# A change to a kernel

A Trainium2 kernel in raw Bass. Each change is traced through the code before it is run; then its result is given, and at the end why.

## The inputs

From the reference program:

~~~python
kernel_name = 'mk_rec_standalone_d1_rec_r8_6bdfae'
_drawn_inputs = setup_inputs
def setup_inputs(seed: int=0):
    np.random.seed(seed)
    _w = jnp.asarray
    def _rec_inputs():
        import jax
        import jax.numpy as jnp
        _rk = jax.random.key(seed)
        r_M = -0.00340659 + 1.00146 * jax.random.normal(jax.random.fold_in(_rk, 1), (512, 512), jnp.float32)
        r_mask = jax.random.bernoulli(jax.random.fold_in(_rk, 2), 0.8999, (1, 512, 6250))
        return (r_M, r_mask)
    r_M, r_mask = _rec_inputs()
    def _L0_rec_setup():
        import jax, jax.numpy as jnp
        import numpy as np
        HEADS = 8
        DIM_HEADS = 64
        LN_EPS = 1e-05
        def layer_norm(x):
            mu = jnp.mean(x, axis=-1, keepdims=True)
            var = jnp.var(x, axis=-1, keepdims=True)
            return (x - mu) / jnp.sqrt(var + LN_EPS)
        key = jax.random.key(seed)
        ks = jax.random.split(key, 12)
        e, n, M_dim, d = (256, 6250, 512, 256)
        inner = HEADS * DIM_HEADS
        s = lambda fan: 1.0 / np.sqrt(fan)
        return {'M': jax.random.normal(ks[0], (e, M_dim), jnp.float32), 'x': jax.random.normal(ks[1], (n, d), jnp.float32), 'mask': jax.random.bernoulli(ks[2], 0.9, (1, e, n)), 'Wq': jax.random.normal(ks[3], (inner, M_dim), jnp.float32) * s(M_dim), 'Wkv': jax.random.normal(ks[4], (2 * inner, d), jnp.float32) * s(d), 'bkv': jax.random.normal(ks[5], (2 * inner,), jnp.float32) * 0.01, 'Wo': jax.random.normal(ks[6], (M_dim, inner), jnp.float32) * s(inner), 'bo': jax.random.normal(ks[7], (M_dim,), jnp.float32) * 0.01, 'W1': jax.random.normal(ks[8], (4 * M_dim, M_dim), jnp.float32) * s(M_dim), 'b1': jax.random.normal(ks[9], (4 * M_dim,), jnp.float32) * 0.01, 'W2': jax.random.normal(ks[10], (M_dim, 4 * M_dim), jnp.float32) * s(4 * M_dim), 'b2': jax.random.normal(ks[11], (M_dim,), jnp.float32) * 0.01}
    _L0_rec_all = _L0_rec_setup()
    _L0_rec_in = {k: v for k, v in _L0_rec_all.items() if k in ('x', 'Wq', 'Wkv', 'bkv', 'Wo', 'bo', 'W1', 'b1', 'W2', 'b2')}
    del _L0_rec_all
    return {'r_M': r_M, 'r_mask': r_mask, 'L0_rec_x': _L0_rec_in['x'], 'L0_rec_Wq': _L0_rec_in['Wq'], 'L0_rec_Wkv': _L0_rec_in['Wkv'], 'L0_rec_bkv': _L0_rec_in['bkv'], 'L0_rec_Wo': _L0_rec_in['Wo'], 'L0_rec_bo': _L0_rec_in['bo'], 'L0_rec_W1': _L0_rec_in['W1'], 'L0_rec_b1': _L0_rec_in['b1'], 'L0_rec_W2': _L0_rec_in['W2'], 'L0_rec_b2': _L0_rec_in['b2']}
def setup_inputs(seed=0):
    import zlib
    import numpy as np
    out = dict(_drawn_inputs(seed))
    spreads = {}
    factors = {'L0_rec_bkv': 5.271, 'L0_rec_bo': 5.614, 'L0_rec_b1': 8.0, 'L0_rec_b2': 6.723}
    for name, (base, spread) in spreads.items():
        noise = np.random.default_rng([zlib.crc32(name.encode()), seed]).standard_normal(out[name].shape)
        drawn = base * np.exp(spread * noise) if base else spread * noise
        out[name] = jnp.asarray(drawn.astype(out[name].dtype))
    for name, factor in factors.items():
        out[name] = (out[name] * factor).astype(out[name].dtype)
    return out
~~~

## The kernel

This version passes the check below. Parts that the changes do not touch are left out, as marked.

~~~python
import math
from contextlib import ExitStack
import concourse.bass as bass
from concourse import mybir
from concourse.alu_op_type import AluOpType as ALU
ACT = mybir.ActivationFunctionType
F32 = mybir.dt.float32
F32R = mybir.dt.float32r
BF16 = mybir.dt.bfloat16
U8 = mybir.dt.uint8
P = 128
E = 512
N = 6250
D = 256
DM = 512
INNER = 512
HEADS = 8
DH = 64
FF = 2048
QT = E // P
PAIRS = HEADS // 2
U = 2 * QT
KT = 7
CHUNK = KT * P
CHUNKS = -(-N // CHUNK)
NPAD = CHUNKS * CHUNK
HALF = CHUNK // 2
TV = 2 * KT
FT = FF // P
DC = D // P
MC = DM // P
BIG = 2.0 ** 100
EPS = 1e-5
SCALE = DH ** -0.5
TERMS = ((0, 0), (0, 1), (1, 0))
RING = 3
TWICE = 3
KEYS_RING = 1
QUAD = 4
LANES = P // QUAD
PAIR_LANDED = 16 * QUAD * QUAD
ROUNDS = (
    ('S E0 E1 W0 W1 W2 W3 X M1 R0 I0',
     'S E0 V1 E1 Z K H L X B1',
     'S E0 E1 F W4 W5 W6 C A X M0 Q',
     'S E0 E1 V2 X B0'),
    ('S E0 E1 W0 W1 W2 W3 X M1',
     'S E0 V3 E1 Z K H L X B1',
     'S E0 E1 F W4 W5 W6 C A X M0',
     'S E0 E1 V4 X B0 I1'),
    ('S E0 V5 E1 W0 W1 X M1',
     'S E0 V6 E1 Z K H J0 L X B1',
     'S E0 E1 F W2 W3 W4 A X R1 M0',
     'S E0 E1 W5 W6 C X B0 J1'),
    ('S E0 E1 W0 W1 W2 W3 X M1',
     'S E0 E1 Z F K H L A X B1',
     'S E0 E1 W4 W5 W6 C X M0',
     'S E0 E1 N0 X B0'),
)
LAST = (
    ('S E0 V5 E1 W0 W1 X M1',
     'S E0 V6 E1 Z K H L X B1',
     'S E0 E1 F W2 W3 W4 A i0 X I2 M0',
     'S E0 E1 W5 v0 W6 d0 X D0 B0'),
    ('S E0 E1 W0 W1 W2 W3 i0 X M1',
     'S E0 E1 Z v0 W4 W5 W6 d0 X D0 B1 O0',
     'S E0 E1 w0 i1 X M0',
     'S E0 E1 w1 v1 X B0'),
)
FIRST = (
    ('S U2 E0 E1 X M1 R0',
     'S E0 E1 Z K H L X B1',
     'S U3 E0 E1 U4 X M0 Q',
     'S U5 E0 E1 U6 X B0'),
    ('S U7 V0 E0 V1 E1 X M1',
     'S E0 E1 Z K H L X B1',
     'S V2 E0 V3 E1 X M0',
     'S E0 V4 E1 X B0'),
)
def chunk_schedule(first, last):
    out = []
    for p in range(PAIRS):
        for t in range(QT):
            table = FIRST if first and p < len(FIRST) else LAST if last and p >= PAIRS - len(LAST) else ROUNDS
            for word in table[p % len(table)][t].split():
                kind, i = word[0], int(word[1:] or 0)
                step = (kind, p, i)
                if kind == "S":
                    step = (kind, p, t)
                elif kind == "E":
                    step = (kind, p, (t, i))
                elif kind == "X":
                    step = (kind, p, t - 1) if t else (kind, p - 1, QT - 1)
                elif kind == "V":
                    step = (kind, 0, i)
                elif kind == "N":
                    if last:
                        continue
                    step = ("V", 1, i)
                elif kind == "U":
                    step = (kind, 0, i)
                elif kind in "WC":
                    step = (kind, p - 2, i)
                elif kind == "w":
                    step = (kind, p - 1, i)
                elif kind in "ivdD":
                    step = (kind, p - 2 + i, (0, 1))
                elif kind in "FA":
                    step = (kind, p - 3, i)
                elif kind in "KHL":
                    step = (kind, p + 1, i)
                elif kind in "MB":
                    step = (kind, p - i, i)
                elif kind == "Z":
                    step = (kind, p - 1, i)
                if first and step[1] < 0 or last and (kind in "JRQ" or step[1] == PAIRS) or not last and kind in "IO":
                    continue
                out.append(step)
    if last:
        a, b = PAIRS - 2, PAIRS - 1
        out.extend([("X", b, 3), ("M", b, 1), ("d", a, (0, 1)), ("B", b, 1), ("D", a, (0, 1)), ("Z", b, 0), ("O", b, 1), ("I", b, 3)])
        out.extend([*(("Y", 0, t) for t in range(QT)), ("i", b, 0), ("v", b, 0), ("w", b, 0), ("d", b, (0,)), ("D", b, (0,))])
        out.extend([*(("Y", 1, t) for t in range(QT)), ("c", 0, 0), ("c", 1, 0), ("c", 2, 0), ("Y", 2, 0), ("Y", 2, 1), ("w", b, 1)])
        out.extend([("l", 0, 0), ("s", 0, 0), ("l", 1, 0), ("d", b, (1,)), ("s", 1, 0), ("D", b, (1,)), ("e", 0, 0), ("m", 0, 0)])
        out.extend([("m", 1, 0), ("Y", 2, 2), ("Y", 2, 3), ("l", 2, 0), ("s", 2, 0), ("e", 1, 0), ("l", 3, 0), ("s", 3, 0), ("e", 2, 0)])
        out.extend([("u", 0, 0), ("u", 1, 0), ("r", 0, 0), ("r", 1, 0), ("m", 2, 0), ("m", 3, 0), ("u", 0, 1), ("u", 1, 1)])
        out.extend([("r", 2, 0), ("r", 3, 0)])
    return out
def build(nc, x, mask, mt, mn, wq, wk, wv, bk, bv, wo, bo, w1, b1, w2, b2, out):
    with ExitStack() as ctx:
        def sb(name, shape, dt, where=ctx):
            return where.enter_context(nc.sbuf_tensor(name, shape, dt))
        def psum(name, shape):
            return ctx.enter_context(nc.psum_tensor(name, shape, F32))
        def sem(name):
            return ctx.enter_context(nc.semaphore(name))
        slot = psum("slot", [P, RING, 2, 512])
        tail = psum("tail", [P, 2, 512])
        tp, outT = tail[:, 0], tail[:, 1]
        ident = sb("ident", [P, P], F32)
        q2 = [sb("q2_hi", [P, PAIRS, E], F32R), sb("q2_lo", [P, PAIRS, E], F32R)]
        acc = sb("acc", [P, PAIRS, QT, P], F32)
        bk_sb = sb("bk_sb", [P, PAIRS], F32)
        bv_sb = sb("bv_sb", [P, PAIRS], F32)
        b1_sb = sb("b1_sb", [P, FT], F32)
        negmax_old = sb("negmax_old", [P, PAIRS, U], F32)
        negmax = sb("negmax", [P, PAIRS, U], F32)
        drop = sb("drop", [P, PAIRS, U], F32)
        alpha = sb("alpha", [P, PAIRS, U], F32)
        psumrow = sb("psumrow", [P, PAIRS, U], F32)
        total = sb("total", [P, PAIRS, U], F32)
        inv = sb("inv", [P, PAIRS, U], F32)
        minus_half = sb("minus_half", [P, 1], F32)
        att = ctx.enter_context(ExitStack())
        wk2 = [sb("wk_hi", [P, DC, INNER], F32R, att), sb("wk_lo", [P, DC, INNER], F32R, att)]
        wv2 = [sb("wv_hi", [P, DC, INNER], F32R, att), sb("wv_lo", [P, DC, INNER], F32R, att)]
        x2 = [sb("x_hi", [P, DC, CHUNK], F32R, att), sb("x_lo", [P, DC, CHUNK], F32R, att)]
        k_raw = sb("k_raw", [P, CHUNK], F32, att)
        kst = [sb("k_hi", [P, 2, CHUNK], F32R, att), sb("k_lo", [P, 2, CHUNK], F32R, att)]
        lower = sb("lower", [P, QT, CHUNK], BF16, att)
        x_raw = sb("x_raw", [P, DC, HALF], F32, att)
        mask_raw = sb("mask_raw", [P, QT, CHUNK], U8, att)
        val = sb("val", [P, KT + TWICE, INNER], F32, att)
        outT_sb = sb("outT_sb", [P, E], F32, att)
        late = att.enter_context(ExitStack())
        x_late = sb("x_late", [P, DC, HALF], F32, late)
        late.close()
        prob = sb("prob", [P, 2, 2, CHUNK], F32, att)
        st = sb("st", [P, 2, QUAD, 2 * KT, 2 * LANES], F32, att)
        moved = att.enter_context(ExitStack())
        pt = sb("pt", [P, 4, QUAD, 2 * KT, 2 * LANES], F32, moved)
        moved.close()
        pre = att.enter_context(ExitStack())
        mt_raw = sb("mt_raw", [P, MC, E], F32, pre)
        wq_raw0 = sb("wq_raw0", [P, MC, P], F32, pre)
        wq_raw = sb("wq_raw", [P, MC, INNER - P], F32, pre)
        wk_raw0 = sb("wk_raw0", [P, DC, P], F32, pre)
        wk_raw = sb("wk_raw", [P, DC, INNER - P], F32, pre)
        wv_raw = sb("wv_raw", [P, DC, INNER], F32, pre)
        wq0 = [sb("wq0_hi", [P, MC, P], F32R, pre), sb("wq0_lo", [P, MC, P], F32R, pre)]
        mt2 = [sb("mt_hi", [P, MC, E], F32R, pre), sb("mt_lo", [P, MC, E], F32R, pre)]
        wq2 = [sb("wq_hi", [P, MC, INNER - P], F32R, pre), sb("wq_lo", [P, MC, INNER - P], F32R, pre)]
        pre.close()
        width = (("wk", DC * INNER * 2 * 4), ("wv", DC * INNER * 2 * 4), ("x2", DC * CHUNK * 2 * 4), ("k_raw", CHUNK * 4),
                 ("kst", 2 * CHUNK * 2 * 4), ("lower", QT * CHUNK * 2), ("x_raw", DC * HALF * 4), ("mask", QT * CHUNK),
                 ("val", (KT + TWICE) * INNER * 4), ("outT", E * 4), ("prob", 4 * CHUNK * 4), ("st0", QUAD * TV * 2 * LANES * 4),
                 ("st1", QUAD * TV * 2 * LANES * 4), ("pt", 0))
        at, start = {}, 0
        for name, size in width:
            at[name], start = start, start + size
        att.close()
        taken = [0]
        def late(name, shape, dt):
            taken[0] += 4 * math.prod(shape[1:])
            return sb(name, shape, dt)
        def up_to(place):
            if at[place] > taken[0]:
                sb(f"kept_{place}", [P, at[place] - taken[0]], U8)
            taken[0] = at[place]
        with ExitStack() as same:
            wo_raw = sb("wo_raw", [P, PAIRS, DM], F32, same)
        wo_lo = late("wo_lo", [P, PAIRS, DM], F32R)
        ao2 = [late("ao_hi", [P, PAIRS, E], F32R), late("ao_lo", [P, PAIRS, E], F32R)]
        wo2 = [late("wo_hi", [P, PAIRS, DM], F32R), wo_lo]
        w1_raw = late("w1_raw", [P, 2, MC, P], F32)
        w2_raw = late("w2_raw", [P, 2, DM], F32)
        b2_sb = late("b2_sb", [P, DM], F32)
        up_to("x_raw")
        m_res = late("m_res", [P, QT, DM], F32)
        invT_sb = late("invT_sb", [P, E], F32)
        bo_sb = late("bo_sb", [P, DM], F32)
        up_to("prob")
        w12 = [late("w1_hi", [P, 2, MC, P], F32R), late("w1_lo", [P, 2, MC, P], F32R)]
        w2_hi = late("w2_hi", [P, 2, DM], F32R)
        stats = late("stats", [P, QT, 6], F32)
        meanvar = late("meanvar", [P, QT, 2], F32)
        var_eps = late("var_eps", [P, QT], F32)
        rstd = late("rstd", [P, QT], F32)
        shift = late("shift", [P, QT], F32)
        up_to("st0")
        hid = late("hid", [P, 2, E], F32)
        hid2 = [late("hid_hi", [P, 2, E], F32R), late("hid_lo", [P, 2, E], F32R)]
        up_to("st1")
        hid2_end = [late("hid_end_hi", [P, E], F32R), late("hid_end_lo", [P, E], F32R)]
        w22_end = [late("w2_end_hi", [P, DM], F32R), late("w2_end_lo", [P, DM], F32R)]
        up_to("pt")
        norm = late("norm", [P, QT, DM], F32)
        mT2 = [late("mT_hi", [P, MC, E], F32R), late("mT_lo", [P, MC, E], F32R)]
        w22 = [w2_hi, late("w2_lo", [P, 2, DM], F32R)]
        wv_in = sem("wv_in")
        mt_in, wq_in, wk_in, x0_in = [[sem(f"{name}_in{i}") for i in range(2)] for name in ("mt", "wq", "wk", "x0")]
        x_in, mask_in, bk_in, bias_in = sem("x_in"), sem("mask_in"), sem("bk_in"), sem("bias_in")
        wo_in, mres_in = sem("wo_in"), sem("mres_in")
        w1_in, w2_in = [sem("w1_in0"), sem("w1_in1")], [sem("w2_in0"), sem("w2_in1")]
        out_done = sem("out_done")
        zeroed, ident_ready = sem("zeroed"), sem("ident_ready")
        mt_hi, wq_hi, wk_hi, wv_hi = sem("mt_hi_s"), sem("wq_hi_s"), sem("wk_hi_s"), sem("wv_hi_s")
        mt_lo, wq_lo, wk_lo, wv_lo = sem("mt_lo_s"), sem("wq_lo_s"), sem("wk_lo_s"), sem("wv_lo_s")
        xhi_ready, xlo_ready = sem("xhi_ready"), sem("xlo_ready")
        filled = [sem(f"filled{j}") for j in range(RING)]
        drained = [sem(f"drained{j}") for j in range(RING)]
        q_filled, q_copied = sem("q_filled"), sem("q_copied")
        qhi_done, qlo_done, khi_done = sem("qhi_done"), sem("qlo_done"), sem("khi_done")
        k0_hi, klo_done = sem("k0_hi"), sem("klo_done")
        lower_ready = sem("lower_ready")
        exp_done = sem("exp_done")
        xposed = sem("xposed")
        landed = [sem(f"landed{b}") for b in range(4)]
        v_filled, v_copied = sem("v_filled"), sem("v_copied")
        f_filled, acc_added = sem("f_filled"), sem("acc_added")
        pv_done = sem("pv_done")
        outT_copied = sem("outT_copied")
        acc_scaled = sem("acc_scaled")
        drop_ready, alpha_ready = sem("drop_ready"), sem("alpha_ready")
        total_scaled, stats_kept = sem("total_scaled"), sem("stats_kept")
        inv_ready, stayed = sem("inv_ready"), sem("stayed")
        aohi, aolo = sem("aohi_s"), sem("aolo_s")
        wohi, wolo, mres_ready = sem("wohi_s"), sem("wolo_s"), sem("mres_ready")
        proj_done, m_ready, ln_step, mres2 = sem("proj_done"), sem("m_ready"), sem("ln_step"), sem("mres2")
        mT_filled, mThi, mTlo = sem("mT_filled"), sem("mThi_s"), sem("mTlo_s")
        w1hi, w1lo, w2hi, w2lo = sem("w1hi_s"), sem("w1lo_s"), sem("w2hi_s"), sem("w2lo_s")
        hid_filled, hidhi, hid_f32, hidlo = sem("hid_filled"), sem("hidhi_s"), sem("hid_f32"), sem("hidlo_s")
        shift_ready, var_kept = sem("shift_ready"), sem("var_kept")
        var_ready, rstd_ready = sem("var_ready"), sem("rstd_ready")
        invT_filled, invT_copied, half_done, half_scaled = sem("invT_filled"), sem("invT_copied"), sem("half_done"), sem("half_scaled")
        down_done, z_ready = sem("down_done"), sem("z_ready")
        def in_register(eng, value):
            return value if isinstance(value, int) else eng.to_reg(value)
        def rows(half):
            return slice(DH * half, DH * half + DH)
        def x_taken(c):
            return 2 * c + 2
        def val_at(kt, parity):
            return kt if kt < TWICE and parity else TWICE + kt
        first_q = slot[:, 1, 0]
        def q_bank(p):
            return tp if p == 2 else outT
        def v_in_outT(c, p, i):
            return isinstance(c, int) and c == 0 and p == 0 and i in (1, 3)
        def pair_no(c, p):
            return c * PAIRS + p
        def is_past(n, bound):
            return not isinstance(n, int) or n >= bound
        def unit_use(c, p, t, h):
            at = 2 * t + h + (1 if t >= 2 else 0)
            before = 3 * pair_no(c, p) + at // RING + (1 if at % RING == 0 else 0)
            if isinstance(c, int) and c == CHUNKS - 1 and p == PAIRS - 1 and t >= 2 and at % RING == KEYS_RING:
                before -= 1
            return at % RING, before
        def keys_use(n):
            return 3 * (n - 1) + 1
        def move_buf(p, g):
            return 2 * (p % 2) + g
        def moved_in_place(c, p):
            return c == CHUNKS - 1 and p == PAIRS - 1
        def turns(c, p):
            return ((1, 2), (3,)) if moved_in_place(c, p) else ((0, 1, 2), (3,))
        def landed_by(c, p):
            return PAIR_LANDED * moves(c, p) - (16 * QUAD if moved_in_place(c, p) else 0)
        def moves(c, p):
            return 2 * c + p // 2 + 1
        def chunks(eng, body):
            for c in range(CHUNKS):
                body(c, chunk_schedule(c == 0, c == CHUNKS - 1), c % 2)
        def hidden_tiles(eng, body):
            for j in range(2):
                body(0, j)
            with eng.Fori(2, FT - 3, 2) as i:
                for j in range(2):
                    body(i, j)
            for j in range(2):
                body(FT - 2, j)
        def is_last(n):
            return isinstance(n, int) and n == FT - 1
        def hid_split(n, j, part):
            return hid2_end[part][:] if is_last(n) else hid2[part][:, j]
        def w2_split(n, j, part):
            return w22_end[part][:] if is_last(n) else w22[part][:, j]
        def per_head(stat, p):
            v = stat[:, p, :].rearrange("p (h t) -> p t h", h=2)
            return v.unsqueeze(3).to_broadcast([P, QT, 2, DH])
        def head(p, h):
            start = P * (p % PAIRS) + DH * h
            return slice(start, start + DH)
        def m_bank(t):
            bank = (outT, slot[:, 2, 1], tp, outT)[t]
            return bank.rearrange("p (k n) -> p k n", k=MC)
        def out_bank(p):
            return tp if p == PAIRS - 1 else outT
        def row_bank(p):
            return slot[:, 2, 0] if p == PAIRS - 1 else tp
        def halves_of(parts):
            return slice(parts[0] * E // 2, (parts[-1] + 1) * E // 2)
        def by_quadrant(t, order):
            return t.rearrange(f"p ({order}) -> p a t i", a=QUAD, t=2, i=LANES)
        def splits(p, parts):
            return p + parts[0] + 1
        def scaled(p, parts):
            return 2 * p + parts[-1] + 1
        def by_head(t):
            return t.rearrange("p t (h d) -> p t h d", h=2)
        def key_half(p, b, part):
            return kst[part][:, p % 2, b * HALF:b * HALF + HALF]
        block = ctx.enter_context(nc.Block())
        @block.sync
        def _(sp):
# ... lines 347 to 358 left out
            sp.dma_start(wv_raw[:], wv).then_inc(wv_in, 16)
            sp.dma_start(bv_sb[:], bv).then_inc(bias_in, 16)
            sp.dma_start(b1_sb[:], b1).then_inc(bias_in, 16)
            def body(c, sched, parity):
                for kind, p, i in sched:
                    if kind == "M":
                        n, buf = pair_no(c, p), move_buf(p, i)
                        read = in_register(sp, KT * (n - 1)) if is_past(n, 2) else None
                        written = in_register(sp, 2 * (QT * n + 2 * i + 2))
                        sp.wait_ge(wv_lo, 1)
                        if isinstance(n, int) and n == 0:
                            sp.wait_ge(wk_lo, 2)
                        if isinstance(n, int) and n < 2:
                            sp.wait_ge(q_filled, PAIRS if n else 1)
                        if read is not None:
                            sp.wait_ge(pv_done, read)
                        sp.wait_ge(xposed, written)
                        for turn in turns(c, p)[0]:
                            for a in (0, 2, 1, 3):
                                b = (a + turn) % QUAD
                                sp.dma_start(pt[LANES * b:LANES * b + LANES, buf, a],
                                             st[LANES * a:LANES * a + LANES, i, b]).then_inc(landed[buf], 16)
                    if kind == "R":
                        taken = in_register(sp, x_taken(c) + i)
                        sp.wait_ge(zeroed, 2)
                        sp.wait_ge(xhi_ready, taken)
                        sp.wait_ge(xlo_ready, taken)
                        src = x[c + 1] if isinstance(c, int) else x[bass.ds(c + 1, 1)].rearrange("a p k n -> (a p) k n")
                        sp.dma_start(x_raw[:], src[:, :, i * HALF:i * HALF + HALF]).then_inc(x_in, 16)
                    if kind == "Q":
                        lowered = in_register(sp, (c + 1) * QT)
                        sp.wait_ge(zeroed, 2)
                        sp.wait_ge(lower_ready, lowered)
                        src = mask[c + 1] if isinstance(c, int) else mask[bass.ds(c + 1, 1)].rearrange("a p k n -> (a p) k n")
                        sp.dma_start(mask_raw[:], src).then_inc(mask_in, 16)
                    if kind == "I" and i == 0:
                        sp.wait_ge(xlo_ready, 2 * CHUNKS)
                        sp.wait_ge(lower_ready, CHUNKS * QT)
                        sp.dma_start(m_res[:, :QT - 1], mn[:, :QT - 1]).then_inc(mres_in, 16)
                    if kind == "I" and i == 1:
                        sp.wait_ge(pv_done, KT * PAIRS * (CHUNKS - 1))
                        sp.dma_start(m_res[:, QT - 1:], mn[:, QT - 1:]).then_inc(mres_in, 16)
                        sp.dma_start(bo_sb[:], bo.to_broadcast([P, DM])).then_inc(mres_in, 16)
                    if kind == "I" and i == 2:
                        sp.wait_ge(filled[KEYS_RING], keys_use(pair_no(c, PAIRS - 1)) + 1)
                        sp.dma_start(wo_raw[:], wo).then_inc(wo_in, 16)
                    if kind == "I" and i == 3:
                        sp.wait_ge(klo_done, PAIRS * CHUNKS - 1)
                        for j, used in unit_use(c, p, QT - 1, 0), unit_use(c, p, QT - 1, 1):
                            sp.wait_ge(filled[j], used + 1)
                        for j in range(2):
                            sp.dma_start(w1_raw[:, j], w1[j]).then_inc(w1_in[j], 16)
                            sp.dma_start(w2_raw[:, j], w2[j]).then_inc(w2_in[j], 16)
                        sp.dma_start(b2_sb[:], b2.to_broadcast([P, DM])).then_inc(bias_in, 16)
            chunks(sp, body)
            with sp.Fori(2, FT - 1, 2) as i:
                for j in range(2):
                    for taken in (w1hi, w1lo, w2hi, w2lo):
                        sp.wait_ge(taken, i - 1 + j)
                    sp.dma_start(w1_raw[:, j], w1[bass.ds(i + j, 1)].rearrange("a p k n -> (a p) k n")).then_inc(w1_in[j], 16)
                    sp.dma_start(w2_raw[:, j], w2[bass.ds(i + j, 1)].rearrange("a p n -> (a p) n")).then_inc(w2_in[j], 16)
            for t in range(QT):
                sp.wait_ge(z_ready, t + 1)
                sp.dma_start(out[t], norm[:, t]).then_inc(out_done, 16)
            sp.wait_ge(out_done, 16 * QT)
        @block.gpsimd
        def _(pool):
            nc.gpsimd.memset(ident[:], 0.0).then_inc(zeroed, 1)
            nc.gpsimd.memset(total[:], 0.0)
            nc.gpsimd.memset(minus_half[:], -0.5)
            nc.gpsimd.memset(acc[:], 0.0)
            nc.gpsimd.memset(negmax_old[:], 3e38).then_inc(zeroed, 1)
            pool.wait_ge(zeroed, 2)
            nc.gpsimd.affine_select(out=ident[:], in_=ident[:], compare_op=ALU.not_equal, fill=1.0, base=0,
                                    pattern=[[-1, P]], channel_multiplier=1).then_inc(ident_ready, 1)
            def lower_tile(t):
                nc.gpsimd.tensor_scalar(lower[:, t], mask_raw[:, t], -1.0, -BIG, ALU.add, ALU.mult).then_inc(lower_ready, 1)
            pool.wait_ge(mask_in, 16)
            for t in range(2):
                lower_tile(t)
            pool.wait_ge(wk_hi, 2)
            nc.gpsimd.tensor_tensor(wk2[1][:, :, P:], wk_raw[:], wk2[0][:, :, P:], ALU.subtract).then_inc(wk_lo, 1)
            for t in range(2, QT):
                lower_tile(t)
            def body(c, sched, parity):
                final = isinstance(c, int) and c == CHUNKS - 1
                if final:
                    pool.wait_ge(lower_ready, CHUNKS * QT)
                    nc.gpsimd.memset(lower[:, :, N - c * CHUNK:], 2 * BIG).then_inc(lower_ready, 1)
                for kind, p, i in sched:
                    if kind == "Z":
                        n, own = pair_no(c, p), p % PAIRS
                        pool.wait_ge(exp_done, U * (n + 1))
                        nc.gpsimd.tensor_tensor(drop[:, own], negmax[:, own], negmax_old[:, own], ALU.subtract).then_inc(drop_ready, 1)
                        read = in_register(pool, n + 1)
                        pool.wait_ge(zeroed, 2)
                        pool.wait_ge(drop_ready, read)
                        nc.gpsimd.tensor_copy(negmax_old[:, own], negmax[:, own]).then_inc(stats_kept, 1)
                        pool.wait_ge(alpha_ready, n + 1)
                        nc.gpsimd.tensor_tensor(total[:, own], total[:, own], alpha[:, own], ALU.mult).then_inc(total_scaled, 1)
                        pool.wait_ge(total_scaled, n + 1)
                        nc.gpsimd.tensor_tensor(total[:, own], total[:, own], psumrow[:, own], ALU.add).then_inc(stats_kept, 1)
                        if is_past(n, PAIRS):
                            pool.wait_ge(acc_added, n - PAIRS + 1)
                        nc.gpsimd.tensor_tensor(by_head(acc[:, own]), by_head(acc[:, own]), per_head(alpha, own), ALU.mult).then_inc(acc_scaled, 1)
                    if kind == "U" and i % 2 == 1:
                        own = i // 2
                        pool.wait_ge(q_copied, own)
                        nc.gpsimd.tensor_copy(q2[0][:, own], outT_sb[:]).then_inc(qhi_done, 1)
                        pool.wait_ge(qhi_done, own + 1)
                        nc.gpsimd.tensor_tensor(q2[1][:, own], outT_sb[:], q2[0][:, own], ALU.subtract).then_inc(qlo_done, 1)
                        if own == 1:
                            pool.wait_ge(wv_hi, 1)
                            nc.gpsimd.tensor_tensor(wv2[1][:], wv_raw[:], wv2[0][:], ALU.subtract).then_inc(wv_lo, 1)
                    if kind == "L":
                        copied, done = in_register(pool, keys_use(pair_no(c, p)) + 1), in_register(pool, pair_no(c, p))
                        pool.wait_ge(zeroed, 2)
                        pool.wait_ge(drained[KEYS_RING], copied)
                        nc.gpsimd.tensor_copy(kst[0][:, p % 2], k_raw[:]).then_inc(khi_done, 1)
                        pool.wait_ge(zeroed, 2)
                        pool.wait_ge(khi_done, done)
                        nc.gpsimd.tensor_tensor(kst[1][:, p % 2], k_raw[:], kst[0][:, p % 2], ALU.subtract).then_inc(klo_done, 1)
                    if kind == "J":
                        half = slice(i * HALF, i * HALF + HALF)
                        read, made = in_register(pool, keys_use(pair_no(c, PAIRS - 1)) + 1), in_register(pool, KT * (c + 1))
                        loaded, taken = in_register(pool, 16 * (2 * c + i + 1)), in_register(pool, x_taken(c) + i + 1)
                        pool.wait_ge(zeroed, 2)
                        if i == 0:
                            pool.wait_ge(v_filled, made)
                            pool.wait_ge(filled[KEYS_RING], read)
                        pool.wait_ge(x_in, loaded)
                        nc.gpsimd.tensor_copy(x2[0][:, :, half], x_raw[:]).then_inc(xhi_ready, 1)
                        pool.wait_ge(xhi_ready, taken)
                        nc.gpsimd.tensor_tensor(x2[1][:, :, half], x_raw[:], x2[0][:, :, half], ALU.subtract).then_inc(xlo_ready, 1)
                    if kind == "S" and p == PAIRS - 1 and not final:
                        j, before = unit_use(c, p, i, 1)
                        read, loaded = in_register(pool, before + 1), in_register(pool, 16 * (c + 2))
                        pool.wait_ge(zeroed, 2)
                        if i == 0:
                            pool.wait_ge(mask_in, loaded)
                        pool.wait_ge(drained[j], read)
                        lower_tile(i)
                    if kind == "O" and i == 0:
                        pool.wait_ge(wo_in, 16)
                        pool.wait_ge(v_filled, KT * CHUNKS)
                        nc.gpsimd.tensor_copy(wo2[0][:], wo_raw[:]).then_inc(wohi, 1)
                        pool.wait_ge(wohi, 1)
                        nc.gpsimd.tensor_tensor(wo2[1][:], wo_raw[:], wo2[0][:], ALU.subtract).then_inc(wolo, 1)
                    if kind == "O" and i == 1:
                        pool.wait_ge(mres_in, 16 * 3)
                        nc.gpsimd.tensor_tensor(m_res[:], m_res[:], bo_sb[:].unsqueeze(1).to_broadcast([P, QT, DM]), ALU.add).then_inc(mres_ready, 1)
                    if kind == "M" and moved_in_place(c, p):
                        n = pair_no(c, p)
                        pool.wait_ge(pv_done, KT * (n - 1))
                        pool.wait_ge(xposed, 2 * (QT * n + 2 * i + 2))
                        for a in range(QUAD):
                            own = slice(LANES * a, LANES * a + LANES)
                            nc.gpsimd.tensor_copy(pt[own, move_buf(p, i), a], st[own, i, a]).then_inc(stayed, 1)
                            pool.wait_ge(stayed, QUAD * i + a + 1)
                    if kind == "l":
                        inv_deviation(p, 0)
                    if kind == "r":
                        pool.wait_ge(bias_in, 16 * 3)
                        pool.wait_ge(m_ready, p + 1)
                        nc.gpsimd.tensor_tensor(m_res[:, p], norm[:, p], b2_sb[:], ALU.add).then_inc(mres2, 1)
            def inv_deviation(t, before):
                pool.wait_ge(var_ready, before + t + 1)
                nc.gpsimd.tensor_scalar(var_eps[:, t:t + 1], meanvar[:, t, 1:2], EPS, None, ALU.add).then_inc(var_kept, 1)
                pool.wait_ge(var_kept, before + t + 1)
                nc.gpsimd.tensor_tensor(rstd[:, t:t + 1], var_eps[:, t:t + 1], minus_half[:], ALU.pow).then_inc(rstd_ready, 1)
                pool.wait_ge(rstd_ready, before + t + 1)
                nc.gpsimd.tensor_scalar(shift[:, t:t + 1], meanvar[:, t, 0:1], rstd[:, t:t + 1], -1.0, ALU.mult, ALU.mult).then_inc(shift_ready, 1)
            chunks(pool, body)
            def hidden_lo(i, j):
                pool.wait_ge(hidhi, i + j + 1)
                nc.gpsimd.tensor_tensor(hid_split(i + j, j, 1), hid[:, j], hid_split(i + j, j, 0), ALU.subtract).then_inc(hidlo, 1)
            hidden_tiles(pool, hidden_lo)
            for t in range(QT):
                inv_deviation(t, QT)
        @block.scalar
        def _(act):
            def keys_hi(p, j):
                nc.scalar.activation(kst[0][:, p % 2].rearrange("p (b n) -> p b n", b=2), slot[:, j, :, :HALF],
                                     ACT.Identity, bias=bk_sb[:, p:p + 1]).then_inc(k0_hi, 1)
            act.wait_ge(wk_in[0], 16)
            nc.scalar.copy(wk2[0][:, :, :P], wk_raw0[:]).then_inc(wk_hi, 1)
            for b in range(2):
                cols = slice(b * HALF, b * HALF + HALF)
                act.wait_ge(x0_in[b], 16)
                nc.scalar.copy(x2[0][:, :, cols], (x_raw, x_late)[b][:]).then_inc(xhi_ready, 1)
            act.wait_ge(wq_in[0], 16)
            nc.scalar.copy(wq0[0][:], wq_raw0[:]).then_inc(wq_hi, 1)
            for i in range(2):
                part = slice(i * MC // 2, (i + 1) * MC // 2)
                act.wait_ge(mt_in[i], 16)
                nc.scalar.copy(mt2[0][:, part], mt_raw[:, part]).then_inc(mt_hi, 1)
            act.wait_ge(bk_in, 16)
            act.wait_ge(filled[0], 1)
            keys_hi(0, 0)
            act.wait_ge(wq_in[1], 16)
            nc.scalar.copy(wq2[0][:], wq_raw[:]).then_inc(wq_hi, 1)
            act.wait_ge(q_filled, 1)
            nc.scalar.activation(q2[0][:, 0], first_q, ACT.Identity, scale=-SCALE).then_inc(qhi_done, 1)
            act.wait_ge(wk_in[1], 16)
            nc.scalar.copy(wk2[0][:, :, P:], wk_raw[:]).then_inc(wk_hi, 1)
            def body(c, sched, parity):
                for kind, p, i in sched:
                    n = pair_no(c, p)
                    if kind == "E":
                        t, h = i
                        j, before = unit_use(c, p, t, h)
                        act.wait_ge(drained[j], before + 1)
                        unit, u = prob[:, t % 2, h], QT * h + t
                        nc.scalar.activation(unit, unit, ACT.Exp, bias=negmax[:, p, u:u + 1], scale=-1.0,
                                             accum_out=psumrow[:, p, u:u + 1]).then_inc(exp_done, 1)
                    if kind == "V":
                        own = c + p
                        act.wait_ge(v_filled, KT * own + i + 1)
                        if i < TWICE and is_past(own, 2):
                            act.wait_ge(pv_done, KT * (PAIRS * (own - 1) - 1) + i + 1)
                        if i >= TWICE and is_past(own, 1):
                            act.wait_ge(pv_done, KT * (PAIRS * own - 1) + i + 1)
                        nc.scalar.copy(val[:, val_at(i, parity ^ p)], outT if v_in_outT(c, p, i) else tp).then_inc(v_copied, 1)
                    if kind == "U" and i % 2 == 1:
                        own = i // 2
                        act.wait_ge(q_filled, own + 1)
                        if own >= 2:
                            act.wait_ge(qlo_done, own)
                        nc.scalar.activation(outT_sb[:], q_bank(own), ACT.Identity, scale=-SCALE).then_inc(q_copied, 1)
                        if own == 1:
                            act.wait_ge(wv_in, 16)
                            nc.scalar.copy(wv2[0][:], wv_raw[:]).then_inc(wv_hi, 1)
                    if kind == "H":
                        act.wait_ge(filled[KEYS_RING], keys_use(n) + 1)
                        if is_past(n, 2):
                            act.wait_ge(klo_done, n - 1)
                        nc.scalar.activation(k_raw[:].rearrange("p (b n) -> p b n", b=2), slot[:, KEYS_RING, :, :HALF],
                                             ACT.Identity, bias=bk_sb[:, p % PAIRS:p % PAIRS + 1]).then_inc(drained[KEYS_RING], 1)
                    if kind == "C":
                        act.wait_ge(pv_done, KT * (n + 1))
                        if isinstance(n, int) and n == 0:
                            act.wait_ge(qlo_done, PAIRS)
                        if is_past(n, 1):
                            act.wait_ge(f_filled, n)
                        nc.scalar.copy(outT_sb[:].rearrange("p (g t a i) -> p g a t i", g=2, a=QUAD, t=2),
                                       outT.rearrange("p (g a t i) -> p g a t i", g=2, a=QUAD, t=2)).then_inc(outT_copied, 1)
                    if kind == "B":
                        buf = move_buf(p, i)
                        read = in_register(act, KT * (n - 1)) if is_past(n, 2) else None
                        written = in_register(act, 2 * (QT * n + 2 * i + 2))
                        act.wait_ge(zeroed, 2)
                        if isinstance(n, int) and n == 0:
                            act.wait_ge(wv_lo, 1)
                            act.wait_ge(wk_lo, 2)
                        if isinstance(n, int) and n < 2:
                            act.wait_ge(q_filled, PAIRS if n else 1)
                        if read is not None:
                            act.wait_ge(pv_done, read)
                        act.wait_ge(xposed, written)
                        for turn in turns(c, p)[1]:
                            for a in (0, 2, 1, 3):
                                b = (a + turn) % QUAD
                                act.dma_start(pt[LANES * b:LANES * b + LANES, buf, a],
                                              st[LANES * a:LANES * a + LANES, i, b]).then_inc(landed[buf], 16)
                    if kind == "Z":
                        act.wait_ge(drop_ready, n + 1)
                        nc.scalar.activation(alpha[:, p % PAIRS], drop[:, p % PAIRS], ACT.Exp).then_inc(alpha_ready, 1)
                    if kind == "v":
                        act.wait_ge(invT_filled, p + 1)
                        if p > 0:
                            act.wait_ge(half_scaled, 2 * p)
                        nc.scalar.copy(invT_sb[:], row_bank(p)).then_inc(invT_copied, 1)
                    if kind == "d":
                        act.wait_ge(half_scaled, scaled(p, i))
                        nc.scalar.activation(ao2[0][:, p, halves_of(i)], outT_sb[:, halves_of(i)], ACT.Identity,
                                             bias=bv_sb[:, p:p + 1]).then_inc(aohi, 1)
                    if kind == "c" and p < 2:
                        up_weights_hi(p, p)
                    if kind == "c" and p == 2:
                        down_weights_hi(0, 0)
                    if kind == "s":
                        layer_scale(p, 0, m_ready)
                    if kind == "m":
                        act.wait_ge(mT_filled, p + 1)
                        nc.scalar.copy(mT2[0][:, :, P * p:P * p + P], m_bank(p)).then_inc(mThi, 1)
            def up_weights_hi(n, j):
                act.wait_ge(w1_in[j], (n - j) * 8 + 16)
                nc.scalar.copy(w12[0][:, j], w1_raw[:, j]).then_inc(w1hi, 1)
            def down_weights_hi(n, j):
                act.wait_ge(w2_in[j], (n - j) * 8 + 16)
                nc.scalar.copy(w2_split(n, j, 0), w2_raw[:, j]).then_inc(w2hi, 1)
            def layer_scale(t, before, done):
                act.wait_ge(shift_ready, before + t + 1)
                nc.scalar.activation(norm[:, t], norm[:, t], ACT.Identity, scale=rstd[:, t:t + 1], bias=shift[:, t:t + 1]).then_inc(done, 1)
            chunks(act, body)
            def hidden_f32(i, j):
                n = i + j
                act.wait_ge(hid_filled, n + 1)
                if not isinstance(n, int) or n >= 2:
                    act.wait_ge(hidlo, n - 1)
                nc.scalar.activation(hid[:, j], slot[:, 2, j], ACT.Relu, bias=b1_sb[:, bass.ds(n, 1)]).then_inc(hid_f32, 1)
                if not isinstance(n, int) or n + 2 < FT:
                    up_weights_hi(n + 2, j)
                if not isinstance(n, int) or n + 1 < FT:
                    if not isinstance(n, int) or 0 < n < FT - 2:
                        act.wait_ge(down_done, n)
                    down_weights_hi(n + 1, 1 - j)
# ... lines 666 to 669 left out
        def _(dve):
            def keys_lo(p, j):
                nc.vector.scalar_tensor_tensor(
                    out=kst[1][:, p % 2].rearrange("p (b n) -> p b n", b=2), in0=slot[:, j, :, :HALF], scalar=bk_sb[:, p:p + 1],
                    in1=kst[0][:, p % 2].rearrange("p (b n) -> p b n", b=2), op0=ALU.add, op1=ALU.subtract).then_inc(drained[j], 1)
# ... lines 675 to 695 left out
            def body(c, sched, parity):
                final = isinstance(c, int) and c == CHUNKS - 1
                for kind, p, i in sched:
                    n = pair_no(c, p)
                    if kind == "S":
                        masks = taken = None
                        if p == 0 and (i == 0 or not final):
                            masks = in_register(dve, CHUNKS * QT + 1 if final else c * QT + i + 1)
                        if i == 0 and is_past(n, PAIRS):
                            taken = in_register(dve, 2 * (n - PAIRS + 1))
# ... lines 706 to 758 left out
                    if kind == "l":
                        if p == 0:
                            dve.wait_ge(mres_ready, 1)
                            dve.wait_ge(xposed, 2 * QT * PAIRS * CHUNKS)
                        dve.wait_ge(proj_done, p + 1)
                        layer_norm(p, slot[:, p // 2, p % 2], 0)
# ... lines 765 to 772 left out
            def layer_norm(t, src, before):
                nc.vector.tensor_tensor(norm[:, t], src, m_res[:, t], ALU.add).then_inc(ln_step, 1)
                dve.wait_ge(ln_step, 2 * (before + t) + 1)
                nc.vector.bn_stats(stats[:, t], norm[:, t]).then_inc(ln_step, 1)
                dve.wait_ge(ln_step, 2 * (before + t) + 2)
                nc.vector.bn_aggr(meanvar[:, t], stats[:, t]).then_inc(var_ready, 1)
            def up_weights_lo(n, j):
                dve.wait_ge(w1hi, n + 1)
                nc.vector.tensor_tensor(w12[1][:, j], w1_raw[:, j], w12[0][:, j], ALU.subtract).then_inc(w1lo, 1)
            def down_weights_lo(n, j):
                dve.wait_ge(w2hi, n + 1)
                nc.vector.tensor_tensor(w2_split(n, j, 1), w2_raw[:, j], w2_split(n, j, 0), ALU.subtract).then_inc(w2lo, 1)
            chunks(dve, body)
            def hidden_hi(i, j):
                n = i + j
                dve.wait_ge(hid_f32, n + 1)
                nc.vector.tensor_copy(hid_split(n, j, 0), hid[:, j]).then_inc(hidhi, 1)
                if not isinstance(n, int) or n + 2 < FT:
                    up_weights_lo(n + 2, j)
                if not isinstance(n, int) or n + 1 < FT:
                    down_weights_lo(n + 1, 1 - j)
# ... lines 794 to 799 left out
        def _(pe):
            def products(dst, stationary, moving, terms):
                for n, (a, b, k) in enumerate(terms):
                    last = nc.tensor.matmul(dst, stationary(a, k), moving(b, k), start=(n == 0), stop=(n == len(terms) - 1))
                return last
            def split(width):
                return [(a, b, k) for a, b in TERMS for k in range(width)]
            def keys_half(p, j, b):
                return products(slot[:, j, b, :HALF], lambda a, k: wk2[a][:, k, P * p:P * p + P],
                                lambda m, k: x2[m][:, k, b * HALF:b * HALF + HALF], split(DC))
# ... lines 810 to 826 left out
            def project(t, start, end):
                terms = [(a, b, k) for k in range(start, end) for a, b in TERMS]
                for n, (a, b, k) in enumerate(terms):
                    last = nc.tensor.matmul(slot[:, t // 2, t % 2], ao2[a][:, k, P * t:P * t + P], wo2[b][:, k],
                                            start=(start == 0 and n == 0), stop=(end == PAIRS and n == len(terms) - 1))
                return last
            def bank_plan(c, sched):
                plan, last = {}, None
                for step in sched:
                    if step[0] in "VF" and not v_in_outT(c, step[1], step[2]):
                        plan[step], last = last, step
                return plan
            def tp_free(c, before):
                if before is None and isinstance(c, int) and c == 0:
                    pe.wait_ge(q_copied, 2)
                    return
                if before is None:
                    pe.wait_ge(v_copied, KT * c + 1)
                elif before[0] == "V":
                    pe.wait_ge(v_copied, KT * (c + before[1]) + before[2] + 1)
                else:
                    pe.wait_ge(acc_added, pair_no(c, before[1]) + 1)
            def ring_free(c):
                emptied = dict(unit_use(c, PAIRS - 1, t, h) for t in range(QT) for h in range(2))
                for j in range(RING):
                    pe.wait_ge(drained[j], emptied[j] + 1)
            def accumulator(p, n, tiles):
                pe.wait_ge(acc_scaled, n + 1)
                for t in tiles:
                    columns = by_quadrant(out_bank(p)[:, halves_of((t // 2,))], "a t i")
                    nc.tensor.matmul(columns[:, :, t % 2], acc[:, p, t], ident[:].rearrange("p (a i) -> p a i", a=QUAD),
                                     start=(t == tiles[0]), stop=False)
            by_moving = sorted(split(MC), key=lambda term: term[1])
            def body(c, sched, parity):
                final = c == CHUNKS - 1
                banks = bank_plan(c, sched)
                for step in sched:
                    kind, p, i = step
                    n = pair_no(c, p)
                    if kind == "S":
                        if isinstance(c, int) and c == 0 and i == 0:
                            pe.wait_ge(qlo_done, p + 1)
                        if i == 0 and is_past(n, 1):
                            pe.wait_ge(klo_done, n)
                        uses = [unit_use(c, p, i, h) for h in range(2)]
                        for j, before in uses:
# ... lines 873 to 1006 left out
            def up(n, j):
                pe.wait_ge(w1lo, n + 1)
                pe.wait_ge(hid_f32, n - 1)
                for i, (a, b, k) in enumerate(by_moving):
                    last = nc.tensor.matmul(slot[:, 2, j], w12[a][:, j, k], mT2[b][:, k], start=(i == 0), stop=(i == len(by_moving) - 1))
                last.then_inc(hid_filled, 1)
            def down(n, j, t, first, last_one):
                for i, (a, b) in enumerate(TERMS):
                    last = nc.tensor.matmul(slot[:, t // 2, t % 2], hid_split(n, j, a)[:, P * t:P * t + P], w2_split(n, j, b),
                                            start=first and i == 0, stop=last_one and i == len(TERMS) - 1)
                return last
            def down_tiles(n, j, first=False):
                pe.wait_ge(w2lo, n + 1)
                pe.wait_ge(hidlo, n + 1)
                for t in range(QT):
                    last = down(n, j, t, first, False)
                last.then_inc(down_done, 1)
# ... lines 1024 to 1045 left out
def layouts(a):
# ... lines 1047 to 1054 left out
    def rows(w, k):
        return w.T.reshape(k, P, -1).transpose(1, 0, 2)
    return {
        "x": x.reshape(CHUNKS, CHUNK, DC, P).transpose(0, 3, 2, 1),
        "mask": mask.reshape(QT, P, CHUNKS, CHUNK).transpose(2, 1, 0, 3),
        "mt": rows(m, MC),
        "mn": m.reshape(QT, P, DM).transpose(1, 0, 2),
# ... lines 1062 to 1073 left out
def kernel(**inputs):
    import numpy as np
    import concourse.bacc as bacc
    from concourse.bass_utils import run_bass_kernel_spmd
    arrays = {f"in_{k}": np.ascontiguousarray(v) for k, v in layouts({k: np.asarray(v) for k, v in inputs.items()}).items()}
    nc = bacc.Bacc("TRN2", target_bir_lowering=False, num_devices=1)
    aps = {k[3:]: nc.dram_tensor(k, v.shape, mybir.dt.from_np(v.dtype), kind="ExternalInput").ap() for k, v in arrays.items()}
    out = nc.dram_tensor("out_z", (QT, P, DM), F32, kind="ExternalOutput").ap()
    build(nc, **aps, out=out)
    r = run_bass_kernel_spmd(nc, [arrays], core_ids=[0])
    return r.results[0]["out_z"].reshape(E, DM)
~~~

## The check

Each version is built for the chip and then run in the instruction-level simulator with its race detector on. The run must end, and the outputs must be finite and agree with the reference within bounds. A version can fail by a data race, a semaphore race, a deadlock, NaN or inf, wrong values, a read of memory that it has not written, or a refusal by the build. The simulator fills memory that was never written with NaN and refuses most reads of bytes that still belong to an earlier tile.

## Change 1, to the kernel above

~~~diff
--- before.py
+++ after.py
@@ -62,9 +62,9 @@
      'S E0 V6 E1 Z K H L X B1',
      'S E0 E1 F W2 W3 W4 A i0 X I2 M0',
      'S E0 E1 W5 v0 W6 d0 X D0 B0'),
-    ('S E0 E1 W0 W1 W2 W3 i0 X M1',
-     'S E0 E1 Z v0 W4 W5 W6 d0 X D0 B1 O0',
-     'S E0 E1 w0 i1 X M0',
+    ('S E0 E1 W0 W1 W2 W3 i0 X M1 O0',
+     'S E0 E1 Z v0 W4 W5 W6 d0 X D0 B1',
+     'S E0 E1 w0 i1 X O1 M0',
      'S E0 E1 w1 v1 X B0'),
 )
 FIRST = (
@@ -118,11 +118,11 @@
                 out.append(step)
     if last:
         a, b = PAIRS - 2, PAIRS - 1
-        out.extend([("X", b, 3), ("M", b, 1), ("d", a, (0, 1)), ("B", b, 1), ("D", a, (0, 1)), ("Z", b, 0), ("O", b, 1), ("I", b, 3)])
+        out.extend([("Z", b, 0), ("X", b, 3), ("M", b, 1), ("d", a, (0, 1)), ("B", b, 1), ("D", a, (0, 1)), ("I", b, 3)])
         out.extend([*(("Y", 0, t) for t in range(QT)), ("i", b, 0), ("v", b, 0), ("w", b, 0), ("d", b, (0,)), ("D", b, (0,))])
-        out.extend([*(("Y", 1, t) for t in range(QT)), ("c", 0, 0), ("c", 1, 0), ("c", 2, 0), ("Y", 2, 0), ("Y", 2, 1), ("w", b, 1)])
-        out.extend([("l", 0, 0), ("s", 0, 0), ("l", 1, 0), ("d", b, (1,)), ("s", 1, 0), ("D", b, (1,)), ("e", 0, 0), ("m", 0, 0)])
-        out.extend([("m", 1, 0), ("Y", 2, 2), ("Y", 2, 3), ("l", 2, 0), ("s", 2, 0), ("e", 1, 0), ("l", 3, 0), ("s", 3, 0), ("e", 2, 0)])
+        out.extend([*(("Y", 1, t) for t in range(QT)), ("Y", 2, 0), ("Y", 2, 1), ("c", 0, 0), ("c", 1, 0), ("w", b, 1)])
+        out.extend([("l", 0, 0), ("s", 0, 0), ("c", 2, 0), ("l", 1, 0), ("s", 1, 0), ("e", 0, 0), ("e", 1, 0), ("d", b, (1,)), ("D", b, (1,))])
+        out.extend([("m", 0, 0), ("m", 1, 0), ("Y", 2, 2), ("Y", 2, 3), ("l", 2, 0), ("s", 2, 0), ("l", 3, 0), ("s", 3, 0), ("e", 2, 0)])
         out.extend([("u", 0, 0), ("u", 1, 0), ("r", 0, 0), ("r", 1, 0), ("m", 2, 0), ("m", 3, 0), ("u", 0, 1), ("u", 1, 1)])
         out.extend([("r", 2, 0), ("r", 3, 0)])
     return out
~~~

### Trace

1. The hunks in order.
   - LAST row 0, turn 0: adds `O0` after `M1` (pool: wo2 split from wo_raw, semaphores wohi, wolo). Turn 1 loses `O0`.
   - LAST row 1, turn 2: adds `O1` between `X` and `M0` (pool: m_res += bo, mres_ready). In the table O is outside all index branches, so step is ("O", p, i).
   - First tail extend: ("Z", b, 0) moves from after D to the front; ("O", b, 1) is removed.
   - Second: ("Y",2,0), ("Y",2,1) move ahead of the three c steps; ("c",2,0) goes to the next line.
   - Third: c2 goes between s0 and l1; d/D of b part 1 move from before/after s1 to after e0, e1; m0 moves to the next line; e1 moves ahead of l2.
   - Fourth: m0 joins m1 before Y 2 2; the e1 after s2 is gone.

2. Table indexing. LAST has two rows and covers p >= PAIRS - 2, so p=2 uses `table[2 % 2]` = row 0 and p=3 row 1. The hunk edits the second row (`'S E0 E1 W0 W1 W2 W3 i0 X M1`), which is p=3. So O0 runs at p=3, t=0, and O1 at p=3, t=2. Only the last chunk uses them: `not last and kind in "IO"` drops others, and LAST is chosen only with `last`.

3. O0, earlier by one turn. Does wo_raw hold its data? wo_raw loads at `I2`, p=2, t=2, which precedes on sync and does not depend on pool's O0; `pool.wait_ge(wo_in, 16)` covers it. The writes go to wo2[0] and wo_lo. `taken` starts at 0: wo_lo occupies 8192 bytes, ao2 16384, wo2_hi 8192, so wo_lo is [0, 8192), ao_hi [8192,16384), ao_lo [16384,24576), wo_hi [24576,32768). wk is [0,16384) and wv [16384,32768). wo_raw shares [0,8192) with wo_lo. wo_hi overlies wv_lo, last read by the V products, and `pool.wait_ge(v_filled, KT * CHUNKS)` closes that: v_filled counts KT per chunk.

4. Does that wait complete without pool? The last chunk's V values: V5 and V6 stand in row p=2, turns 0 and 1, of LAST; V0..V4 stood in earlier rows (N0 of the previous chunk, then ROUNDS p=0,1). All precede p=3. The next question is what pool did earlier that it now delays. In p=3 turn 0 pool has, in order: S (final, skipped), M1 of p-1=2 (`("M", p - i, i)`, pair 2, not moved in place, so nothing), then O0; then turn 1's Z for p=2. Since O0 waits on wo_in and v_filled only, neither depends on Z of pair 2. No cycle.
   wo_in depends on sync: filled[KEYS_RING] ≥ keys_use + 1 of pair 3, a K step at p=2 turn 1. On sync before I2 stand M steps that wait xposed for earlier units. M1 of pair 1 at p=2 turn 0, then M0 of pair 2 after I2. Nothing there awaits p=3 pool work. Closed.

5. Readers of wo2 use wohi/wolo, and Y on PE consumes them late. O0 earlier only raises these sooner. wo_lo is written in place over wo_raw elementwise: `wo2[1][:], wo_raw[:], wo2[0][:]` same address input/output, after wohi. Unchanged instructions. Is anything else in [24576,32768) or [0,8192) live one turn later? wk_lo/wk_hi readers are keys; wk_hi is 8192 bytes (DC*INNER*4 = 4096; two parts 8192). Correction: DC=2, INNER=512, 4 bytes gives 4096 per part, width 8192 for wk, wv [8192,16384), x2 from 16384: 2*896*2*4 = 14336 to 30720, k_raw [30720,34304). wo_raw is PAIRS*DM*4 = 8192, so wo_raw covers exactly wk hi and lo. ao_hi [8192,16384) covers wv, ao_lo [16384,24576) x2, wo_hi [24576,32768) x2's x_lo tail and 2048 bytes of k_raw.

6. So wo_hi overlaps k_raw. Who uses k_raw last? H writes it and L on pool reads it for pair p+1. In LAST, H and L of p=2 turn 1 give pair 3; row p=3 has none. L runs on pool itself before O0 in program order: `tensor_copy(kst[0][:, p % 2], k_raw[:])` and the subtract `klo_done`. O0 then writes wo2[0] over k_raw bytes [30720,32768).
   Is L's read ordered before O0's write? Both are on pool, with no wait on klo_done between. The Trainium skill (GPSIMD engine) says cores start the next instruction without waiting for other cores, but core k serves its own 16 partitions, and both instructions use all 128 partitions with each partition's bytes handled by the same core in sequence; a read by core k precedes core k's later write of the same partition. A WAR on one engine's in-order queue appears elsewhere in the printed code: `S` lower_tile and L itself rewriting after. In O0's old place there was intervening Z of pair 2, with waits `exp_done`, `drop_ready`, and so on, and none names klo_done. Hence in the old place the same pair was likewise unordered by klo_done except indirectly: exp_done ≥ U*27 for pair 2 does not need klo_done of pair 3. So the ordering relation rests on the queue alone in both placements. In-order reading before a later write is what the FIFO gives.
   Also the H write on ACT to k_raw is followed by L through drained. x_lo bytes: PE keys of pair 3 read x2; wo_in waited filled for them, as `I2` waits keys_use(pair 3)+1. V products wait v_filled. Pool's J steps are dropped on last. Closed.

7. O1 at p=3 turn 2: waits `mres_in` 48. The loads are I0 (p=0) and I1 (p=1) on sync, with I1 waiting pv_done ≥ KT*PAIRS*(CHUNKS-1), the previous chunk's products. W of pairs p-2 = -2, -1 in rows 0 and 1 finish these by p=1 turn 2, before p=3. m_res is at x_raw's place, DM*QT*4 = 8192, plus invT 2048, bo 2048: 12288. x_raw starts at 34304+14336 (kst) + 7168 (lower) = 55808; x_raw 3584, mask 3584, val 10*2048 = 20480. m_res covers to 64000, so 1024 bytes of val slots 0; invT and bo reach 68096 inside val slots 0..2.
   O1 rewrites only m_res, already landed by the DMA; no new bytes. Its first slots are val 0..2, the TWICE set for one parity; CHUNKS = 7, last c=6, parity 0, so val_at gives slots 3..9, and slots 0..2 belonged to c=5, whose products I1 awaits. Safe.
   Pool order: O1 ahead of M0 of pair 3, which awaits pv_done and xposed; nothing upstream of mres_in needs it. m_res readers: l on DVE through mres_ready ≥ 1. The r step writes m_res later on pool. Closed.

8. Z of b moved to the front. For pool: Z waits exp_done ≥ U*(n+1), all eight exps of pair 3; E steps on ACT all precede (E1 of p=3 turn 3). ACT's order is now Z (drop_ready wait, alpha), then d, then B. Before, ACT's d and B preceded Z. Pool order: Z then M1, where M0/M1 are moved in place. Could Z wait on something behind itself? Pool Z needs alpha_ready ≥ n+1 from ACT's Z, which needs drop_ready from pool: given first. `acc_added ≥ n - PAIRS + 1` = pair 23's, the A step at p=2 (p-3 = -1), earlier. ACT reaches its Z after B0 of pair 3 (turn 3), which waits xposed for 2*(QT*n+2), that is units t=0,1, transposed by X on DVE; these X precede. DVE's Z, if any, is left out, as are X and PE's uses, but acc_scaled comes from pool. DVE's X b,3 then does not wait on pool's Z unless st slot reuse does so.

9. negmax_old, psumrow and total in Z are pair 3's own columns; psumrow is complete at exp_done. negmax is written by DVE in S of pair 3, before exps. Alpha is read by pool only. ACT's d a reads half_scaled from DVE (the pair 2 w/d machinery), not Z. Closed.

10. c0, c1 (ACT w1 hi) and c2 (w2 hi) need w1_in/w2_in from I3, which is still issued in line one. I3 waits klo_done ≥ 27 = PAIRS*CHUNKS-1 and filled of the last units. w1_raw sits at 32768.., 4096*... = 2*4*128*4 = 4096, w2_raw 4096, b2 2048: ends 43008, inside k_raw and kst (34304–48640). Written after S of pair 3. Unaffected.
   w12 lies at prob: prob starts 55808+3584+3584+20480+2048 = 85504, 14336 bytes. w12 hi/lo 8192, w2_hi 4096, stats onward small. ACT's c writes w12 over prob; what orders it after DVE's X reads of prob? Formerly program order after d(a), v(b), d(b, (0,)), all still ahead of c0 on ACT, and v(b) depends on PE's invT, which waits for inv_ready from ("i", b, 0), after X. Kept. Stats at l also follows c0 and waits xposed for all units.

11. PE order: Y 2 0/1 now precede ("w", b, 1)—they did before; on PE c has no printed step.
    Does e0 overwrite outT while pair 3 still needs it? out_bank(3) = tp, so pair 3's output and w read tp; row_bank(3) = slot[:,2,0]. m_bank(1) = slot[:,2,1], distinct from row_bank's bank. No clash. e0 was before m0 on all engines, still so. e1 formerly came after m0 and m1! Old order: e0, m0, m1, Y, l2, s2, e1. On ACT m1 waits mT_filled ≥ 2, given by PE's e1; ACT has l/s2 after m1, and s2 is ACT. Old: ACT m1 waits e1, PE's e1 follows Y 2 2/2 3, no ACT s2 needed: fine. New: e1 earlier, simpler.

12. Can m1 start? m1 needs m_ready ≥ 2 from s1 on ACT, which now precedes d(b,(1,)). l1 needs proj_done ≥ 2. When does proj_done rise: Y 2 0 / Y 2 1 is project of... Y phases 0, 1, 2 over tiles; `project(t, start, end)` with end == PAIRS as the final group. Y 2 0/1 covers pair 3 for tiles 0,1, which needs D b (0,) (columns 0..255), ahead in the second line. Y 2 2/3 needs D b (1,), ahead in the new fourth line.
    ACT: c0, c1, s0 (shift_ready 1, pool l0), c2, s1, d b(1) (half_scaled from w b 1), m0 (mT_filled 1), m1 (2), s2. DVE: w b1, l0, c2?, l1, D, m0, m1, l2. DVE's c2 waits w2hi ≥1, from ACT after s0; s0 awaits pool l0, which awaits DVE l0: earlier. No cycle. ACT's s1 awaits pool l1 after DVE's c2 and l1: fine.

13. Tails of buffers: c2 writes w2_hi; w2_lo is at pt's region, norm too; norm writes at l0 are at pt start. In old order c2 preceded l0; w2_lo overlays pt territory read by PE w products of pair 2. norm [pt start, +8192), mT 16384, w2_lo. Pt reads of pair 2 finished by half_done, which d a on DVE waits for before l0. Later is safer. m0 writing mT later as well.

14. m_bank(2) = tp at m2: still after d b(1), which reads tp after w. m_bank(3) = outT at m3, after m0; e2's position kept. DVE's share of d, D, e and PE's Y and m waits are in left-out lines (body partly left out).

15. PSUM neighbours: m1 writes slot[:,2,1] beside Y 2 2 in slot[:,1,*]: different banks. Is slot[:,2,1] free earlier? Its last use is a ring unit of pair 3, read by DVE before X; row 0 is a separate bank. xposed-linked l0 wait of `2 * QT * PAIRS * CHUNKS` precedes s1, hence m1 through m_ready. Closed provided PE waits m_ready, left out.

16. Weighing: every moved step keeps its waits by count, and counts in p order remain (wohi, mres_ready, mT_filled, m_ready, half_scaled, alpha_ready). The riskiest access is O0's write of wo_hi over x_lo and k_raw, closed by `pool.wait_ge(wo_in, 16)` after the keys' filled wait and by pool's own order after L. The remaining doubt is in left-out body lines. The forecast is a pass.

Verdict before the run: it passes the check (chance of passing: 77 in 100).

### Result

The version failed with a data race.

~~~text
RaceCondition: Single-core race (core 0)
WRITE(wo_hi) without proper synchronization with prior op READ(k_raw) which is Pool instruction #256, but this WRITE is only synchronized with Pool instructions through #255.
Prior Instruction I-1648 :  PL TensorTensor wait:S[khi_done]>=27 out=[dt.float32r@k_lo_set+896:[[1792, 128], [1, 896]]] in=[dt.float32@k_raw_set:[[896, 128], [1, 896]], dt.float32r@k_hi_set+896:[[1792, 128], [1, 896]]] op=AluOpType.subtract  update:S[klo_done]++1
Current Instruction I-1651 :  PL TensorCopy wait:S[v_filled]>=49 out=[dt.float32r@wo_hi_set:[[2048, 128], [1, 2048]]] in=[dt.float32@wo_raw_set:[[2048, 128], [1, 2048]]]  update:S[wohi_s]++1
~~~

## Trying a fix

The message pairs Pool's `klo_done` subtract (I-1648, waiting `khi_done` >= 27), which reads `k_raw`, with the `wo_hi` copy (I-1651, waiting `v_filled` >= 49). `k_raw` starts at byte 30720 of a partition and `wo_hi` ends at 32768, so 2048 bytes overlap. Step 6 finds this pair but accepts queue order. Before the change, pair 2's Z stood between: its `alpha_ready` >= 27 follows ACT's exps of pair 3, whose scores PE starts after `klo_done` >= 27; the link through `drained` likely rests on left-out DVE lines. The hunk line adding `O0` after `M1` puts the copy ahead of that Z. `wo_in` and `v_filled` do not count the subtract. The repair must make O0 wait for `klo_done` 27; waiting there keeps the earlier place.

~~~diff
--- before.py
+++ after.py
@@ -502,4 +502,5 @@
                         pool.wait_ge(wo_in, 16)
                         pool.wait_ge(v_filled, KT * CHUNKS)
+                        pool.wait_ge(klo_done, PAIRS * CHUNKS - 1)
                         nc.gpsimd.tensor_copy(wo2[0][:], wo_raw[:]).then_inc(wohi, 1)
                         pool.wait_ge(wohi, 1)
~~~

L runs for pairs 1 to 27, so `klo_done` reaches exactly 27, the count that I3 also awaits. The last L stands earlier on Pool, so the wait cannot deadlock, and it completes the `k_raw` read before `wo_hi` is written. The `x_lo` readers remain covered by `wo_in` and `v_filled`. No memory is added. The remaining risk is a second race in the reordered tail, where several PE and DVE lines are left out. Chance of passing: 85 in 100.

The patched version passed the check.

The pass confirms that the added `klo_done` wait closes the reported race and that no second fault lay behind it in the check. The patch cures the fault with a real order, for both halves of `k_raw`'s use in `L`. All of change 1 stays; only an overlap of O0 with the end of the last `L` is given up. The try marks its `drained` link as likely, since it rests on left-out DVE lines. Its byte numbers 30720 and 32768 count from the start of the region that the `att` and late tensors share, not from the start of the partition. Its "must" is too strong: O0 needs some wait that follows the last subtract, or an explicit drain, and leaving O0 behind `Z` would also serve. The patched version was not run on a chip.

## Why change 1 failed

The rule comes from the message: Pool's queue order does not cover this write after read, and a wait or an explicit drain must. Before the change, the waits in `Z` supplied it: first Pool's own wait on `drop_ready`, which a Pool instruction issued after `L`'s subtract raises, and again `pool.wait_ge(alpha_ready, n + 1)`, through ACT and PE's `pe.wait_ge(klo_done, n)`, with the DVE link between them inferred, since its lines are left out.

On a chip, likely no harm (not run): both instructions start at partition 0 over 128, and the Trainium skill's GPSIMD page says a core starts the next instruction after finishing its share, so the same core reads, then writes, each partition. The checker is stricter than that.

The trace in hindsight. Step 6 found the exact pair and closed it on "In-order reading before a later write is what the FIFO gives". That argues about the chip, whereas the check orders this Pool write after a Pool read only through a wait or an explicit drain.

The support offered, "the ordering relation rests on the queue alone in both placements", is false for the old place. The step named `exp_done` and `drop_ready` and followed neither `drop_ready` nor `alpha_ready`; either would have shown what the move removed. The `Z` code itself hints at the rule: it waits on `drop_ready` before Pool overwrites its own operand `negmax_old`.

Step 6's other support, that a like write after read stands in `lower_tile` and in `L`, also fails. No printed Pool instruction reads `lower`, and `L` rewrites `kst` only after `drained[KEYS_RING]`, which ACT's `H` raises after `act.wait_ge(klo_done, n - 1)`. Step 16 repeated the error as "by pool's own order after L".

Step 3's claim that `wo_hi` overlies wv_lo was also wrong; steps 5 and 6 replaced it with x_lo and `k_raw`. Step 1's "LAST row 0, turn 0" was a slip for row 1, which step 2 put right.

To carry over. When a Pool step that writes reused bytes moves ahead of another step, trace each wait of the step it passes, through the other engines, to the last Pool read of those bytes; this checker does not accept Pool's queue order for a write after a read.
